# A change to a kernel

A Trainium2 kernel in Tile. Each change is traced through the code before it is run; then its result is given, and at the end why.

## The inputs

From the reference program:

~~~python
kernel_name = 'mk_conv_seq_d4_conv_nhwc256_5b2b37'
~~~

The reference program's inputs, by name, type and shape:

~~~text
x: float32 [4, 64, 256, 256]
L0_conv_z: float32 [1, 256, 33]
L0_conv_Xw1: float32 [33, 64]
L0_conv_Xb1: float32 [64]
L0_conv_Xw2: float32 [64, 64]
L0_conv_Xb2: float32 [64]
L0_conv_Xw3: float32 [64, 64]
L0_conv_Xb3: float32 [64]
L0_conv_Xwo: float32 [64, 64]
L0_conv_Xfreq: float32 [1, 64]
L0_conv_Yw1: float32 [33, 64]
L0_conv_Yb1: float32 [64]
L0_conv_Yw2: float32 [64, 64]
L0_conv_Yb2: float32 [64]
L0_conv_Yw3: float32 [64, 64]
L0_conv_Yb3: float32 [64]
L0_conv_Ywo: float32 [64, 64]
L0_conv_Yfreq: float32 [1, 64]
L0_conv_bias: float32 [64]
L1_conv_v: float32 [2, 1, 1, 256, 256]
L1_conv_conv_w: float32 [2, 64, 64]
L1_conv_tau: float32 [2, 1, 1, 256, 256]
L2_conv_z: float32 [1, 256, 33]
L2_conv_Xw1: float32 [33, 64]
L2_conv_Xb1: float32 [64]
L2_conv_Xw2: float32 [64, 64]
L2_conv_Xb2: float32 [64]
L2_conv_Xw3: float32 [64, 64]
L2_conv_Xb3: float32 [64]
L2_conv_Xwo: float32 [64, 64]
L2_conv_Xfreq: float32 [1, 64]
L2_conv_Yw1: float32 [33, 64]
L2_conv_Yb1: float32 [64]
L2_conv_Yw2: float32 [64, 64]
L2_conv_Yb2: float32 [64]
L2_conv_Yw3: float32 [64, 64]
L2_conv_Yb3: float32 [64]
L2_conv_Ywo: float32 [64, 64]
L2_conv_Yfreq: float32 [1, 64]
L2_conv_bias: float32 [64]
L3_conv_z: float32 [1, 256, 33]
L3_conv_Xw1: float32 [33, 64]
L3_conv_Xb1: float32 [64]
L3_conv_Xw2: float32 [64, 64]
L3_conv_Xb2: float32 [64]
L3_conv_Xw3: float32 [64, 64]
L3_conv_Xb3: float32 [64]
L3_conv_Xwo: float32 [64, 64]
L3_conv_Xfreq: float32 [1, 64]
L3_conv_Yw1: float32 [33, 64]
L3_conv_Yb1: float32 [64]
L3_conv_Yw2: float32 [64, 64]
L3_conv_Yb2: float32 [64]
L3_conv_Yw3: float32 [64, 64]
L3_conv_Yb3: float32 [64]
L3_conv_Ywo: float32 [64, 64]
L3_conv_Yfreq: float32 [1, 64]
L3_conv_bias: float32 [64]
~~~

## The kernel

This version passes the check below. Parts that the changes do not touch are left out, as marked.

~~~python
import math
from contextlib import ExitStack
import numpy as np
import concourse.bass as bass
import concourse.tile as tile
from concourse import mybir
from concourse._compat import with_exitstack
F32 = mybir.dt.float32
AF = mybir.ActivationFunctionType
ALU = mybir.AluOpType
PSUM = bass.MemoryType.PSUM
DRAM = bass.MemoryType.DRAM
P = 128
B, C, N = 4, 64, 256
ROW = 64
BLOCKS = N // ROW
HALF = N // 2
EMB, ORDER = 33, 64
CONV = ("L0_conv_", "L2_conv_", "L3_conv_")
NL = len(CONV)
PERIOD = N + ROW
ITEMS = 3
SPAN = ITEMS * PERIOD
REPEATS = 20
COPIES = 2 * REPEATS * ITEMS
FIRST = 4
GROUPS = 2
NB = B // GROUPS
CI = 4 // NB
M = CI * NB
ROUNDS = C // CI
HALVES = 2 * ROUNDS
STEPS = C
FULL = 2
A_PIECES = 2 * BLOCKS + 2
C_PIECES = 4 * BLOCKS + 2
AHEAD = 3
SHRINK = (1, 2, 3, 5, 6, 10, 11, 12, 14, 15)
W = 2 * N
PAIR = 2 * 2 * ROUNDS * NB * W + NB * W
IMAGES = (GROUPS, NB, ROUNDS, CI, BLOCKS, ROW, N)
TO_ROUNDS = (0, 2, 1, 5, 3, 4, 6)
INV_2PI = float(np.float32(1.0 / (2.0 * math.pi)))
ROUND = 12582912.0
C1 = 6.28125
C2 = float(np.float32(round((2.0 * math.pi - C1) * 2**21) / 2**21))
C3 = float(np.float32(2.0 * math.pi - C1 - C2))
PI = float(np.nextafter(np.float32(math.pi), np.float32(0.0)))
@with_exitstack
def conv_haar_kernel(
    ctx: ExitStack, tc: tile.TileContext, x, zT, w1, wbd, cols, wo, decay, wo_first, decay_first, bias, forward, inverse, wrow, pack, v, v_rows, out
):
    nc = tc.nc
    ctx.enter_context(tc.manual_schedule())
    const = ctx.enter_context(tc.tile_pool(name="const", bufs=1))
    dram = ctx.enter_context(tc.tile_pool(name="dram", bufs=1, space=DRAM))
    def coefficients(name):
        return dram.tile([CI, STEPS // 2, PAIR], F32, tag=name, name=name)
    coef = [coefficients(f"coef{g}") for g in range(GROUPS)]
    mixed = [coefficients(f"mixed{g}") for g in range(GROUPS)]
    unshrunk = coefficients("unshrunk")
    filt = [dram.tile([ROUNDS, 2, REPEATS, ITEMS, PERIOD], F32, tag=f"filt{l}", name=f"filt{l}") for l in range(NL)]
    def pool(name, bufs, stack=ctx, **kw):
        return stack.enter_context(tc.tile_pool(name=name, bufs=bufs, reuse_waits="tile", **kw))
    ac = pool("ac", 2)
    acps = pool("acps", 4, space=PSUM)
    def big(tag, name, bufs):
        return ac.tile([P, 2 * M, N], F32, tag=tag, name=name, bufs=bufs)
    def blocks(images):
        return images.rearrange("p (i k) j -> p i k j", i=2)
    rings = [acps]
    asked = [0]
    def banks(name):
        ring = rings[asked[0] % len(rings)]
        asked[0] += 1
        return [ring.tile([P, 2, N], F32, tag="ps", name=f"{name}_{r}") for r in range(2)]
    def load_x(t):
        grp, r = divmod(t, ROUNDS)
        xs = big("in", f"x_{t}", 3)
        n = CI if grp == 0 else 2 * M
        for k in range(0, 2 * M, n):
            nc.sync.dma_start(xs[:, k : k + n], x[grp, r, :, k : k + n])
        return xs
    def load_toeplitz(l, t):
        both = ac.tile([P, SPAN - ROW], F32, tag="toep", name=f"toep{l}_{t}", bufs=4)
        for r in range(2):
            start = filt[l].offset + (t % ROUNDS * 2 + r) * REPEATS * SPAN
            src = bass.AP(filt[l].tensor, start, [[SPAN - 4, 16], [SPAN - 1, 4], [1, SPAN - ROW]])
            nc.sync.dma_start(both[r * ROW : (r + 1) * ROW], src)
        return both
    early = ctx.enter_context(ExitStack())
    mp = early.enter_context(tc.tile_pool(name="mlp", bufs=1))
    mps = early.enter_context(tc.tile_pool(name="mlp_ps", bufs=2, space=PSUM))
    rings += [acps, pool("wide", 2, early, space=PSUM)]
    def constant(name, src, shape):
        t = mp.tile(shape, F32, tag=name, name=f"{name}_sb")
        nc.sync.dma_start(t, src)
        return t
    z_sb = constant("z", zT, [EMB, NL, N])
    w1_sb = constant("w1", w1, [EMB, NL, P])
    cols_sb = constant("cols", cols, [P, NL, 4])
    wbd_sb = [constant("wbd0", wbd[:, 0], [P, 2, P])]
# ... lines 103 to 106 left out
    def network(ls):
        n = len(ls)
        st = {}
        def part(name, width=N, bufs=1):
            return mp.tile([P, n, width], F32, tag=f"{name}{n}", name=f"{name}{ls[0]}", bufs=bufs)
        def product(d):
            ps = st["ps"] = mps.tile([P, n, N], F32, tag="ps", name=f"mlp_ps{ls[0]}{d}")
            for e, l in enumerate(ls):
                if d == 0:
                    nc.tensor.matmul(ps[:, e, :], w1_sb[:, l, :], z_sb[:, l, :], start=True, stop=True)
                else:
                    nc.tensor.matmul(ps[:, e, :], wbd_sb[l][:, d - 1, :], st["h"][:, e, :], start=True, stop=True)
        def shift(d):
            u, k, ps = part("u"), part("k"), st["ps"]
            for e, l in enumerate(ls):
                nc.vector.tensor_scalar(
                    u[:, e, :], ps[:, e, :], cols_sb[:, l, d : d + 1], cols_sb[:, l, 3:4], ALU.add, ALU.mult
                )
            st["u"], st["k"] = u, k
        def reduce(step):
            u, k = st["u"], st["k"]
            if step == 0:
                nc.vector.tensor_scalar(k, u, INV_2PI, ROUND, ALU.mult, ALU.add)
            elif step == 1:
                nc.vector.tensor_scalar(k, k, ROUND, None, ALU.subtract)
            elif step < 5:
                nc.vector.scalar_tensor_tensor(u, k, -(C1, C2, C3)[step - 2], u, ALU.mult, ALU.add)
            else:
                nc.vector.tensor_scalar(u, u, PI, -PI, ALU.min, ALU.max)
        def sine():
            st["h"] = part("h", bufs=2)
            nc.scalar.activation(st["h"], st["u"], AF.Sin)
        def repeated(r):
            ps = mps.tile([COPIES, N], F32, tag="ps", name=f"mlp_first{r}")
            nc.tensor.matmul(ps, wo_first_sb[:, r], st["h"][:, 0], start=True, stop=True)
            t = repeats[r]
            nc.vector.tensor_tensor(t[:, :N], ps, decay_first_sb[:, r], ALU.mult)
            nc.sync.dma_start(filt[0][r].rearrange("h c k e -> (h c k) e"), t)
        def last(e, k):
            l = ls[e]
            if k == 0:
                filters[l] = mp.tile([HALVES, ITEMS, PERIOD], F32, tag=f"padded{l}", name=f"padded{l}")
                nc.vector.memset(filters[l], 0.0)
            ps = st[l, k] = mps.tile([HALVES, N], F32, tag="ps", name=f"mlp_out{l}_{k}")
            nc.tensor.matmul(ps, wo_sb[:, l, k], st["h"][:, e, :], start=True, stop=True)
        def decayed(e, k):
            l = ls[e]
            nc.vector.tensor_tensor(filters[l][:, k, :N], st[l, k], decay_sb[:, k], ALU.mult)
        pieces = []
        for d in range(3):
            pieces += [lambda d=d: product(d), lambda d=d: shift(d), *(lambda k=k: reduce(k) for k in range(6)), sine]
        if ls == [0]:
            pieces += [lambda r=r: repeated(r) for r in range(2)]
            pieces += [lambda r=r: first_toep.append(load_toeplitz(0, r)) for r in range(2)]
            pieces += [lambda r=r: repeated(r) for r in range(2, FIRST)]
        ends = [(f, e, k) for e in range(n) for k in range(ITEMS) for f in (last, decayed)]
        return pieces + [lambda f=f, e=e, k=k: f(e, k) for f, e, k in ends]
    filters = {}
    first_toep = []
    repeats = [mp.tile([COPIES, PERIOD], F32, tag=f"first{r}", name=f"first{r}") for r in range(FIRST)]
    for t in repeats:
        nc.gpsimd.memset(t, 0.0)
    def spread(l, begin, end, parts):
        def put(copies):
            at = slice(2 * begin, 2 * end)
            src = filters[l][at].rearrange("p k e -> p (k e)").unsqueeze(1)
            to = filt[l].rearrange("t h c k e -> (t h) c (k e)")[at, copies]
            nc.sync.dma_start(to, src.to_broadcast([2 * (end - begin), copies.stop - copies.start, SPAN]))
        n = REPEATS // parts
        return [lambda c=c: put(slice(c * n, (c + 1) * n)) for c in range(parts)]
    first_x = [load_x(0)]
    forward_sb = const.tile([P, ROW], F32, tag="forward", name="forward_sb")
    nc.sync.dma_start(forward_sb, forward)
    inverse_sb = const.tile([P, ROW], F32, tag="inverse", name="inverse_sb")
    nc.sync.dma_start(inverse_sb, inverse)
    wrow_sb = const.tile([P, N], F32, tag="wrow", name="wrow_sb")
    nc.sync.dma_start(wrow_sb, wrow.partition_broadcast(P))
    bias_sb = const.tile([P, NL * C], F32, tag="bias", name="bias_sb")
    nc.sync.dma_start(bias_sb, bias.partition_broadcast(P))
    for p in network([0]):
        p()
    rest = []
    rest.append(lambda: wbd_sb.extend(constant(f"wbd{l}", wbd[:, l], [P, 2, P]) for l in (1, 2)))
    rest += network([1, 2])
    rest += spread(1, 0, ROUNDS, 10) + spread(2, 0, ROUNDS, 10)
    TILES = [(r, c) for r in range(2) for c in range(2)]
    def half(r):
        return slice(r * ROW, (r + 1) * ROW)
    def toeplitz(ps, data, t, j):
        for k in range(BLOCKS):
            for r, c in TILES:
                nc.tensor.matmul(
                    ps[r][half(c), j % 2, k * ROW :],
                    data[half(r), c, k, bass.ts(j, ROW)],
                    t(r, c)[:, : N - k * ROW],
                    start=k == 0,
                    stop=k == BLOCKS - 1,
                    tile_position=(r * ROW, c * ROW),
                )
    def haar(ps, pairs, matrix):
        for r, c in TILES:
            nc.tensor.matmul(
                ps[r][half(c)].rearrange("p h k -> p (h k)"),
                matrix[half(r)],
                pairs(r, c).rearrange("p h k -> p (h k)"),
                start=True,
                stop=True,
                tile_position=(r * ROW, c * ROW),
            )
    def filters_x(toep):
        return lambda r, c: toep[half(r), c * PERIOD : c * PERIOD + N]
    def filters_y(toep):
        return lambda r, c: toep[half(r), CI * PERIOD :]
    def forward_free(src, dst, name):
        cur, half = src, HALF
        whole = dst.rearrange("p n (k q) -> p n k q", k=BLOCKS)
        to = dst.rearrange("p n (k q) -> p (n k) q", k=BLOCKS)
        while half > 0:
            sums = nxt = None
            if half > 1:
                nxt = ac.tile([P, 2 * M, half], F32, tag=f"h{half}", name=f"{name}{half}", bufs=1)
# ... lines 228 to 244 left out
            half //= 2
    def diffs(src, half):
        if half < BLOCKS:
            return src.rearrange("p n (k q) -> p n k q", k=BLOCKS)[:, :, half : 2 * half, 0]
        m = half // BLOCKS
        return src.rearrange("p n (k q) -> p (n k) q", k=BLOCKS)[:, :, m : 2 * m]
    def scales(src):
        half = 2
        while half < N:
# ... lines 254 to 256 left out
    def inverse_free(src, dst, name, engine):
        blocks = src.rearrange("p n (k q) -> p n k q", k=BLOCKS)
        cur, half = blocks[:, :, 0:1, 0], 1
        while half < N:
            o = dst
            if half < HALF:
                o = ac.tile([P, 2 * M, 2 * half], F32, tag=f"h{2 * half}", name=f"{name}{2 * half}", bufs=1)
# ... lines 264 to 278 left out
    waiting = []
    def later(op):
        waiting.append(op)
    def flush():
        ops = list(waiting)
        waiting.clear()
        for op in ops:
            op()
    def run(ops, count):
        for _ in range(count):
            next(ops, None)
    def all_rows(grp_tile, r, images, joined):
        parts = images.rearrange("(m q) (h n) k -> q m h (n k)", q=2, h=2)
        n = NB * W
        pairs = []
        for q in range(2):
            for h in (slice(0, 2),) if joined else (slice(0, 1), slice(1, 2)):
                at = grp_tile.offset + ((h.start * 2 + q) * ROUNDS + r) * n
                rows = [[PAIR, P // 2], [2 * ROUNDS * n, h.stop - h.start], [1, n]]
                pairs.append((bass.AP(grp_tile.tensor, at, rows), parts[q][:, h]))
        return pairs
    def phase_a():
        total = GROUPS * ROUNDS
        st = [dict() for _ in range(total)]
        def filters(t):
            if t < total:
                st[t]["toep"] = first_toep[t] if t < len(first_toep) else load_toeplitz(0, t)
        def load(t):
            if t < total:
                st[t]["x"] = first_x[t] if t < len(first_x) else load_x(t)
        def rows(t, j):
            s = st[t]
            if j == 0:
                s["y"] = big("t0", f"ay_{t}", 2)
            if j % 2 == 0:
                s["ps"] = banks(f"a1ps{j}_{t}")
            toeplitz(s["ps"], blocks(s["x"]), filters_x(s["toep"]), j)
            if j % 2:
                for r, ps in enumerate(s["ps"]):
                    y = blocks(s["y"])[:, r, j - 1 : j + 1]
                    later(lambda y=y, ps=ps: nc.scalar.copy(y, ps))
        def columns(t, j):
            s = st[t]
            if j == 0:
                s["x1"] = big("m0", f"x1_{t}", 2)
            if j % 2 == 0:
                s["ps2"] = banks(f"a2ps{j}_{t}")
            toeplitz(s["ps2"], blocks(s["y"]), filters_y(s["toep"]), j)
            if j % 2:
                for e, ps in enumerate(s["ps2"]):
                    later(lambda e=e, ps=ps: residual(t, e, j, ps))
            if j == BLOCKS - 1:
                s["fw"] = big("m1", f"fw_{t}", 2)
                s["ops"] = forward_free(s["x1"], s["fw"], f"f{t}_")
        def residual(t, e, j, ps):
# ... lines 334 to 336 left out
            nc.vector.scalar_tensor_tensor(to, old, bias_sb[:, c : c + 1], ps, ALU.mult, ALU.add)
        def product(t, bp):
            s = st[t]
            if bp == 0:
                s["f"] = big("out", f"f_{t}", 2)
            two = banks(f"a3ps{bp}_{t}")
            fw = blocks(s["fw"])
            haar(two, lambda r, c: fw[half(r), c, 2 * bp : 2 * bp + 2], forward_sb)
            for b, ps in enumerate(two):
                f = s["f"][:, 4 * bp + 2 * b : 4 * bp + 2 * b + 2]
                w = wrow_sb.unsqueeze(1).to_broadcast([P, 2, N])
                later(lambda f=f, ps=ps, w=w: nc.vector.tensor_tensor(f, ps, w, ALU.mult))
        def store(t):
            for to, f in all_rows(coef[t // ROUNDS], t % ROUNDS, st[t]["f"], t >= ROUNDS):
                nc.sync.dma_start(to, f)
            st[t].clear()
        middle = BLOCKS + 2
        def piece(t, j):
            flush()
            if t == 0 and j == 0:
                filters(0)
                filters(1)
                load(0)
                load(1)
            if t == 0 and j < BLOCKS:
                copies[j]()
            if j == 2:
                filters(t + 2)
            if j < middle and 1 < t:
                run(st[t - 2]["ops"], 3 if j < BLOCKS else 2)
            if j < BLOCKS:
                if t < total:
                    rows(t, j)
            elif j < middle:
                if 2 < t:
                    product(t - 3, j - BLOCKS)
            elif 0 < t <= total:
                columns(t - 1, j - middle)
            if j == middle + 1 and t > 2:
                store(t - 3)
            if j == A_PIECES - 1:
                load(t + 2)
        copies = spread(0, FIRST, ROUNDS, BLOCKS)
        pieces = [lambda t=t, j=j: piece(t, j) for t in range(total) for j in range(A_PIECES)]
        last = [lambda: [piece(total, j) for j in range(BLOCKS + 1)]]
        last += [lambda j=j: piece(total, j) for j in range(BLOCKS + 1, A_PIECES)]
        last += [lambda bp=bp: (flush(), product(total - 2, bp)) for bp in range(2)]
        t = total - 1
        end = [lambda: (flush(), run(st[t]["ops"], 16), store(t - 1))]
        end += [lambda bp=bp: (flush(), product(t, bp)) for bp in range(2)]
        end.append(lambda: (flush(), store(t)))
        return pieces, last, end
    def phase_b(grp):
        units = 2 * STEPS
        mixers = []
        def raw(u):
            return grp == GROUPS - 1 and u % 2 == 1 and FULL <= u // 2 < STEPS
        st = [dict() for _ in range(STEPS)]
        un = [dict() for _ in range(units)]
        pieces = []
        def step_of(ap, s, images):
            n = NB * W
            at = ap.offset + s // 2 * PAIR + s % 2 * P // CI * n
            rows = bass.AP(ap.tensor, at, [[n, P // CI], [STEPS // 2 * PAIR, CI], [1, n]])
            return rows, images.rearrange("p b w -> p (b w)")
        def load_f(s):
            if s >= STEPS:
                return
            d = st[s]
            d["f"] = bp.tile([P, NB, W], F32, tag="ft", name=f"ft_{grp}_{s}", bufs=4)
            rows, f = step_of(coef[grp], s, d["f"])
            nc.sync.dma_start(f, rows)
        def load_v(s):
# ... lines 410 to 413 left out
            def fetch(first, count, tag):
                n = 2 * count * W
                t = bp.tile([P, count, 2, W], F32, tag=tag, name=f"{tag}_{grp}_{first}_{s}", bufs=3)
                at = v.offset + s * P * 4 * W + first * 2 * W
                nc.sync.dma_start(t.rearrange("p i k w -> p (i k w)"), bass.AP(v.tensor, at, [[4 * W, P], [1, n]]))
                d["v"] += [t[:, i, 0] for i in range(count)]
                d["tau"] += [t[:, i, 1] for i in range(count)]
            fetch(0, 2 if grp < GROUPS - 1 else 1, "v")
            if grp == GROUPS - 1 and not raw(2 * s + 1):
                fetch(1, 1, "raw")
        def four(name, at, b):
            tiles = [st[s][name] for s in range(2)]
            tiles.append(bp.tile([P, NB, W], F32, tag="m", name=f"spare_{name}_{grp}_{b}", bufs=3))
            return [t[at, b, bass.ts(h, N)] for t in tiles for h in range(2)]
        def join(image):
            a, b, c, d, t, u = four("f", half(image), image)
            op = nc.vector.tensor_tensor
            op(t, a, b, ALU.add)
            op(b, a, b, ALU.subtract)
            op(u, c, d, ALU.add)
# ... lines 434 to 438 left out
        def part():
# ... lines 440 to 447 left out
            op(d, b, d, ALU.subtract)
            op(b, t, u, ALU.subtract)
        def mix(u):
            s, i = divmod(u, 2)
            un[u]["f4"] = bps.tile([P, NB, W], F32, tag="f4", name=f"f4_{grp}_{u}", bufs=1)
            for b in range(NB):
                for r in range(2):
                    q = r ^ b
                    nc.tensor.matmul(
                        un[u]["f4"][half(q), b, :],
                        mixers[0][half(r), bass.ts(i, C)],
                        st[s]["f"][half(r), b],
                        start=True,
                        stop=True,
                        tile_position=(r * ROW, q * ROW),
                    )
        def both(u, name):
            return st[u // 2][name][u % 2].unsqueeze(1).to_broadcast([P, NB, W])
        def multiply(u):
            if raw(u):
                t = st[u // 2]["raw"] = bp.tile([P, NB, W], F32, tag="raw", name=f"raw_{grp}_{u}", bufs=3)
                nc.vector.tensor_copy(t, un[u]["f4"])
                return
            un[u]["x"] = bp.tile([P, NB, W], F32, tag="x", name=f"x_{grp}_{u}", bufs=2)
            nc.vector.tensor_tensor(un[u]["x"], un[u]["f4"], both(u, "v"), ALU.mult)
        def sign(u):
            if raw(u):
                return
            un[u]["m"] = bp.tile([P, NB, W], F32, tag="m", name=f"m_{grp}_{u}", bufs=3)
            nc.scalar.activation(un[u]["m"], un[u]["x"], AF.Sign)
        def magnitude(u):
            if raw(u):
                return
            un[u]["a"] = bps.tile([P, NB, W], F32, tag="a", name=f"a_{grp}_{u}", bufs=1)
            nc.scalar.activation(un[u]["a"], un[u]["x"], AF.Abs)
        def less(u):
            if raw(u):
                return
            nc.vector.tensor_tensor(un[u]["a"], un[u]["a"], both(u, "tau"), ALU.subtract)
        def threshold(u):
            if raw(u):
                return
            nc.vector.scalar_tensor_tensor(un[u]["m"], un[u]["a"], 0.0, un[u]["m"], ALU.max, ALU.mult)
        def exchange(s):
            st[s]["other"] = bp.tile([P, W], F32, tag="other", name=f"other_{grp}_{s}", bufs=2)
            for q in range(2):
                nc.scalar.copy(st[s]["other"][half(q)], st[s]["f"][half(1 - q), 1])
        def add(u):
            s, i = divmod(u, 2)
            if raw(u):
                un[u].clear()
                return
            m = un[u]["m"]
            if i:
                nc.gpsimd.tensor_tensor(st[s]["g"], st[s]["g"], m, ALU.add)
            else:
                g = st[s]["g"] = bp.tile([P, NB, W], F32, tag="gt", name=f"gt_{grp}_{s}", bufs=3)
                nc.gpsimd.tensor_tensor(g[:, 0], m[:, 0], st[s]["f"][:, 0], ALU.add)
                nc.gpsimd.tensor_tensor(g[:, 1], m[:, 1], st[s]["other"], ALU.add)
            un[u].clear()
        def store(s):
            to, g = step_of(mixed[grp], s, st[s]["g"])
            nc.sync.dma_start(to, g)
            st[s].clear()
        def store_raw(s):
            if s < FULL:
                t = st[s]["raw"] = bp.tile([P, NB, W], F32, tag="raw", name=f"none_{grp}_{s}", bufs=3)
                nc.gpsimd.memset(t, 0.0)
            to, g = step_of(unshrunk, s, st[s]["raw"])
            nc.sync.dma_start(to, g)
        def piece(u, j):
            s, i = divmod(u, 2)
            if j == 0:
                if u < units:
                    multiply(u)
                if 0 < u <= units:
                    less(u - 1)
                if 1 < u <= units + 1:
                    add(u - 2)
                if i == 0 and s == 3:
                    part()
                    store(0)
                    store(1)
                if i == 0 and s > 3 and not raw(2 * s - 3):
                    store(s - 2)
                if i and raw(2 * s - 1):
                    store(s - 1)
            elif j == 1:
                if u + 1 < units:
                    mix(u + 1)
                if u < units:
                    sign(u)
                if i and s < STEPS and grp == GROUPS - 1:
                    store_raw(s)
                if 0 < u <= units:
                    threshold(u - 1)
                if i == 0 and s > 0:
                    load_v(s + 2)
                    load_f(s + 3)
            else:
                if u < units:
                    magnitude(u)
                if i == 0 and s < STEPS:
                    exchange(s)
        def start():
            mixers.append(bp.tile([P, P], F32, tag="mix", name=f"mix_{grp}", bufs=1))
            nc.sync.dma_start(mixers[0], pack)
            for s in range(4):
                load_f(s)
            for s in range(3):
                load_v(s)
        pieces += [start] + [lambda: None] * 10 + [lambda: [join(b) for b in range(NB)], lambda: mix(0)]
        for u in range(units + 2):
            for j in range(3):
                pieces.append(lambda u=u, j=j: piece(u, j))
        pieces.append(lambda: piece(units + 2, 0))
        return pieces
    def phase_c():
        total = GROUPS * ROUNDS
        alone = total - ROUNDS
        st = [dict() for _ in range(total)]
        def load(t):
            if t >= total:
                return
            st[t]["g"] = big("in", f"g_{t}", 3)
            st[t]["scales"] = scales(st[t]["g"])
            for rows, g in all_rows(mixed[t // ROUNDS], t % ROUNDS, st[t]["g"], False):
                nc.sync.dma_start(g, rows)
        def load_raw(t):
            if alone <= t < total:
                r = st[t]["raw"] = late["sb"].tile([P, 2 * M, N], F32, tag="raw", name=f"raw_{t}", bufs=2)
                for rows, to in all_rows(unshrunk, t % ROUNDS, r, False):
                    nc.sync.dma_start(to, rows)
        def load_rows():
            late["rows"] = late["sb"].tile([P, 2, 2, W], F32, tag="rows", name="rows")
# ... lines 583 to 588 left out
        def shrink(t, k):
# ... lines 590 to 592 left out
            def split(name, h):
                return s[name].rearrange("p (s b h) k -> p s b (h k)", s=2, b=NB)[:, h]
            def rows(k, h):
                return late["rows"][:, k, h].unsqueeze(1).to_broadcast([P, NB, W])
            h, op = divmod(SHRINK.index(k), 5) if k in SHRINK else (0, -1)
            if op == 0:
                if h == 0:
                    s["shrunk"] = late["sb"].tile([P, 2 * M, N], F32, tag="shrunk", name=f"shrunk_{t}", bufs=2)
                s["x"] = late["ps"].tile([P, NB, W], F32, tag="x", name=f"x_{t}_{h}")
# ... lines 602 to 611 left out
        def scaled(t, count):
            if count and 1 < t < total:
                run(st[t]["scales"], count)
        def filters(t, l):
            if t < total:
                st[t]["toep", l] = load_toeplitz(l, t)
# ... lines 618 to 626 left out
        def step(t, count):
            if t < total:
                run(st[t]["ops"], count)
        def product(t, h):
            if t >= total:
                return
            s = st[t]
            if h == 0:
                s["y"] = big("m1", f"z_{t}", 2)
            two = banks(f"c0ps{h}_{t}")
            ci = s["ci"].rearrange("p (s b h) k -> p s b h k", s=2, b=2)
            haar(two, lambda r, c: ci[half(r), h, c], inverse_sb)
            for e, ps in enumerate(two):
                z = blocks(s["y"])[:, e, 2 * h : 2 * h + 2]
                copy = nc.vector.tensor_copy if e and t >= alone else nc.scalar.copy
                later(lambda z=z, ps=ps, copy=copy: copy(z, ps))
        def rows(t, l, j):
            s = st[t]
            if j == 0:
                s["half", l] = big("t0", f"ch{l}_{t}", 2)
            if j % 2 == 0:
                s["ps", l] = banks(f"c{l}r{j}_{t}")
            toeplitz(s["ps", l], blocks(s["y"]), filters_x(s["toep", l]), j)
            if j % 2:
                for r, ps in enumerate(s["ps", l]):
                    y = blocks(s["half", l])[:, r, j - 1 : j + 1]
                    later(lambda y=y, ps=ps: nc.scalar.copy(y, ps))
        def columns(t, l, j):
            s = st[t]
            if j == 0:
                s["new"] = big("out", f"o_{t}", 2) if l == 2 else big("m0", f"cy_{t}", 2)
            if j % 2 == 0:
                s["ps", l] = banks(f"c{l}c{j}_{t}")
            toeplitz(s["ps", l], blocks(s["half", l]), filters_y(s["toep", l]), j)
            if j % 2:
                new, old = blocks(s["new"]), blocks(s["y"])
                for e, ps in enumerate(s["ps", l]):
                    later(lambda e=e, ps=ps: residual(t, l, e, j, new, old, ps))
            if j == BLOCKS - 1:
                s["y"] = s["new"]
        def residual(t, l, e, j, new, old, ps):
# ... lines 668 to 670 left out
            if l == 2 and t == total - 1:
                nc.sync.dma_start(blocks(out[t // ROUNDS, t % ROUNDS])[:, e, j - 1 : j + 1], to)
        def store(t):
            if t < total - 1:
                n = 2 * CI if t < alone else CI
                for k in range(0, 2 * M, n):
                    nc.sync.dma_start(out[t // ROUNDS, t % ROUNDS][:, k : k + n], st[t]["y"][:, k : k + n])
            st[t].clear()
        R1, C2, R2, C1 = 0, BLOCKS + 1, 2 * BLOCKS + 1, 3 * BLOCKS + 2
        def piece(t, j):
            flush()
            if j == 0:
                if t == 0:
                    load(2)
                sums(t + 2)
            if j == (BLOCKS if t == 0 else 1):
                load(t + 3)
            if j == 2:
                filters(t + 1, 1)
            if j == C2 + BLOCKS + 1 and t > 1:
                store(t - 2)
            if j == R2 + BLOCKS:
                filters(t, 2)
            first = t == alone - AHEAD
            if t >= alone - AHEAD:
                if j == 0 and first:
                    load_raw(alone)
                    load_rows()
                if j == 2 and first:
                    scale_rows()
                if j == BLOCKS + 1:
                    load_raw(t + AHEAD + 1)
                shrink(t + AHEAD, j - 2 * first)
            if R1 <= j < R1 + BLOCKS:
                if t < total:
                    rows(t, 1, j - R1)
            elif C2 <= j < C2 + BLOCKS:
                if 1 < t:
                    columns(t - 2, 2, j - C2)
            elif R2 <= j < R2 + BLOCKS:
                if 0 < t <= total:
                    rows(t - 1, 2, j - R2)
            elif j >= C1:
                if t < total:
                    columns(t, 1, j - C1)
            else:
                product(t + 1, int(j > BLOCKS))
            if t == 0:
                scaled(3, 2 * (2 * BLOCKS <= j < C1))
                scaled(2, int(j > 0))
            else:
                scaled(t + 3, {8: 3, 9: 2, 15: 1, 16: 1}.get(j, 0))
            if j > 0:
                step(t + 2, 1)
        def start():
            load(0)
            load(1)
            filters(0, 1)
            sums(0)
            sums(1)
        before = [start] + [lambda t=t: step(t, 4) for t in range(2) for _ in range(4)]
        haar_first = [lambda h=h: (flush(), product(0, h)) for h in range(2)]
        pieces = [lambda t=t, j=j: piece(t, j) for t in range(total + 2) for j in range(C_PIECES)]
        pieces.append(lambda: (flush(), store(total - 1)))
        return before, haar_first, pieces
    def beside(main, side, lead, tail, weights=(1,)):
        weights = [weights[k % len(weights)] for k in range(len(main))]
        all_of = sum(weights[lead : len(main) - tail])
        done = 0
        for k, p in enumerate(main):
            p()
            want = len(side) * sum(weights[lead : k + 1]) // max(1, all_of)
            for q in side[done:want]:
                q()
            done = max(done, want)
    late = {}
    (a, a_last, a_end), (c_before, c_first, c) = phase_a(), phase_c()
    cut_a, cut_c = (ROUNDS + 2) * A_PIECES + BLOCKS + 4, (ROUNDS - AHEAD) * C_PIECES
    beside(a[:cut_a], rest, 2, 3 * A_PIECES)
    early.close()
    rings[:] = [acps]
    during = ctx.enter_context(ExitStack())
    bp = pool("b", 2, during)
    bps = pool("bps", 2, during, space=PSUM)
    beside(a[cut_a : -2 * A_PIECES], phase_b(0), 2, 0)
    a, head = a[-2 * A_PIECES :], A_PIECES + BLOCKS
    beside(a[:head], c_before[:1], A_PIECES - 1, 0)
    beside(a[head:], c_before[1:5], 0, 2)
    beside(a_last, c_before[5:], 0, 5)
    during.close()
    bp = pool("b2", 2, during)
    bps = pool("bps2", 2, during, space=PSUM)
    mid = 3 * BLOCKS + 2
    main = c_first + a_end[:1] + c[:BLOCKS] + c[mid:C_PIECES] + a_end[1:] + c[BLOCKS:mid] + c[C_PIECES:cut_c]
    beside(main, phase_b(1), len(c_first) + len(a_end) + 2 * BLOCKS, 0)
    during.close()
    rings[:] = [acps, acps, pool("wide2", 2, space=PSUM)]
    late["sb"] = pool("late", 1)
    late["ps"] = pool("late_ps", 1, space=PSUM)
    beside(c[cut_c:], [], 0, 0)
def _haar(n):
    m = np.eye(n)
# ... lines 773 to 780 left out
    at = np.zeros((BLOCKS, ROW), np.int64)
    for k in range(BLOCKS):
        at[k, 0] = k
# ... lines 784 to 787 left out
def _decay():
    t = np.linspace(0.0, 1.0, N, dtype=np.float32)[None, :]
    deltas = np.linspace(math.log(0.01) / 1.5, math.log(0.01) / 0.3, C, dtype=np.float32)[:, None]
    d = np.exp(-t * np.abs(deltas)).astype(np.float32)
    return np.concatenate([d, d / np.float32(2 * N)], axis=0)
def _blocks(a, b):
    m = np.zeros((2 * ORDER, 2 * ORDER), np.float32)
    m[:ORDER, :ORDER] = a
    m[ORDER:, ORDER:] = b
    return m
def kernel(**inputs):
# ... lines 799 to 807 left out
    def by_block(name):
        return ordered(name)[1].reshape(BLOCKS, ROW, N).transpose(1, 0, 2).reshape(ROW, BLOCKS * N)
    def by_row(name):
        m = ordered(name)
        m = m.reshape(2, 2, 2, ROW // 2, 2, N).transpose(3, 1, 4, 0, 2, 5)
        return m.reshape(STEPS, 2, 2, W)
    signs = np.sign(full)[order][:ROW, :ROW]
    signs[0] = 1.0
    scaled = signs * w[order][:ROW, None] / math.sqrt(N)
    signs = signs * w[order][:ROW, None]
    pack = a["L1_conv_conv_w"].transpose(2, 0, 1).reshape(C, P)
    v = np.stack([by_row("v"), by_row("tau")], axis=3)
    filters = [[[r * CI, r * CI + 1, C + r * CI + h] for h in range(2)] for r in range(ROUNDS)]
    filters = np.array(filters).reshape(HALVES, ITEMS)
    first = np.repeat(filters.reshape(ROUNDS, 2, 1, ITEMS)[:FIRST], REPEATS, axis=2).reshape(FIRST, COPIES)
    wo = [_blocks(a[p + "Xwo"], a[p + "Ywo"]) for p in CONV]
    arrays = {
        "x": f(a["x"].reshape(IMAGES).transpose(TO_ROUNDS).reshape(GROUPS, ROUNDS, P, CI * BLOCKS, N)),
        "zT": f(np.stack([a[p + "z"].reshape(N, EMB).T for p in CONV], axis=1)),
        "w1": f(np.stack([np.concatenate([a[p + "Xw1"], a[p + "Yw1"]], axis=1) for p in CONV], axis=1)),
        "wbd": f(
            np.stack(
                [np.stack([_blocks(a[p + "X" + w], a[p + "Y" + w]) for w in ("w2", "w3")], axis=1) for p in CONV],
                axis=1,
            )
        ),
        "cols": f(
            np.stack(
# ... lines 836 to 841 left out
                ],
                axis=1,
            )
        ),
        "wo": f(np.stack([w[:, filters.T] for w in wo], axis=1)),
        "decay": f(_decay()[filters]),
        "wo_first": f(np.stack([wo[0][:, c] for c in first], axis=1)),
        "decay_first": f(np.stack([_decay()[c] for c in first], axis=1)),
        "bias": f(np.concatenate([a[p + "bias"] for p in CONV])),
        "forward": f(np.concatenate([signs.T, signs.T[:, np.arange(ROW) ^ 1]]).astype(np.float32)),
        "inverse": f(np.concatenate([scaled] * 2).astype(np.float32)),
        "wrow": f(w[order].astype(np.float32)),
        "pack": f(np.concatenate([pack, pack])),
        "v": f(np.repeat(v[:, :, None], C, axis=2)),
        "v_rows": f(np.stack([by_block("v"), by_block("tau")], axis=1)),
    }
    nc = bacc.Bacc("TRN2", target_bir_lowering=False, num_devices=1)
    args = [
        nc.dram_tensor(f"in_{n}", m.shape, mybir.dt.from_np(m.dtype), kind="ExternalInput").ap()
        for n, m in arrays.items()
    ]
    args.append(nc.dram_tensor("out", arrays["x"].shape, F32, kind="ExternalOutput").ap())
# ... lines 864 to 869 left out
~~~

## The check

Each version is built for the chip and then run in the instruction-level simulator with its race detector on. The run must end, and the outputs must be finite and agree with the reference within bounds. A version can fail by a data race, a semaphore race, a deadlock, NaN or inf, wrong values, a read of memory that it has not written, or a refusal by the build. The simulator fills memory that was never written with NaN and refuses most reads of bytes that still belong to an earlier tile. Tile gives a tile its slot at its first write; tiles of one tag take their slots in the order in which the code first writes them, while other ready work may be reordered; a deadlock over slots is found when the kernel is built. The race detector takes semaphore waits and drains, with what follows from them, as order. Queue order serves between TensorE's matmuls and transposes, except in the row-tile case below; on another engine it does not order a compute instruction's write after an earlier compute instruction's read, whatever the distance. It also counts as data races, when nothing orders them, two engines on one PSUM bank and 32-partition quadrant, reads included; two matmuls from different row tiles of one tiling mode into one bank and quadrant; and two Pool instructions in which different Q7 cores both read or both write the same 16 partitions, the cores being counted from each operand's start partition. A wait on an engine's compute instruction covers its earlier compute instructions. Most reads of SBUF or PSUM bytes last written under another tensor's name are refused, padding included.

## Change 1, to the kernel above

~~~diff
--- before.py
+++ after.py
@@ -48,7 +48,7 @@
 PI = float(np.nextafter(np.float32(math.pi), np.float32(0.0)))
 @with_exitstack
 def conv_haar_kernel(
-    ctx: ExitStack, tc: tile.TileContext, x, zT, w1, wbd, cols, wo, decay, wo_first, decay_first, bias, forward, inverse, wrow, pack, v, v_rows, out
+    ctx: ExitStack, tc: tile.TileContext, x, zT, w1, wbd, cols, wo, decay, wo_first, decay_first, bias, bias_pairs, forward, folds, inverse, wrow, pack, v, v_rows, out
 ):
     nc = tc.nc
     ctx.enter_context(tc.manual_schedule())
@@ -77,7 +77,7 @@
     def load_x(t):
         grp, r = divmod(t, ROUNDS)
         xs = big("in", f"x_{t}", 3)
-        n = CI if grp == 0 else 2 * M
+        n = CI if grp == 0 else M
         for k in range(0, 2 * M, n):
             nc.sync.dma_start(xs[:, k : k + n], x[grp, r, :, k : k + n])
         return xs
@@ -88,6 +88,15 @@
             src = bass.AP(filt[l].tensor, start, [[SPAN - 4, 16], [SPAN - 1, 4], [1, SPAN - ROW]])
             nc.sync.dma_start(both[r * ROW : (r + 1) * ROW], src)
         return both
+    def load_hankel(t):
+        rows = ac.tile([P, SPAN - ROW], F32, tag="toep", name=f"hankel_{t}", bufs=4)
+        for r in range(2):
+            start = filt[0].offset + (t % ROUNDS * 2 + r) * REPEATS * SPAN + PERIOD - ROW + 1
+            src = bass.AP(filt[0].tensor, start, [[SPAN + 4, 16], [SPAN + 1, 4], [1, PERIOD + N]])
+            nc.sync.dma_start(rows[half(r), : PERIOD + N], src)
+        return rows
+    middle = ctx.enter_context(ExitStack())
+    fp = pool("fold", 1, middle)
     early = ctx.enter_context(ExitStack())
     mp = early.enter_context(tc.tile_pool(name="mlp", bufs=1))
     mps = early.enter_context(tc.tile_pool(name="mlp_ps", bufs=2, space=PSUM))
@@ -183,9 +192,14 @@
     nc.sync.dma_start(wrow_sb, wrow.partition_broadcast(P))
     bias_sb = const.tile([P, NL * C], F32, tag="bias", name="bias_sb")
     nc.sync.dma_start(bias_sb, bias.partition_broadcast(P))
+    folds_sb = fp.tile([P, 2, 2, ROW], F32, tag="folds", name="folds_sb")
+    pairs_sb = fp.tile([P, ROUNDS], F32, tag="pairs", name="pairs_sb")
     for p in network([0]):
         p()
-    rest = []
+    def load_folds():
+        nc.sync.dma_start(folds_sb, folds)
+        nc.sync.dma_start(pairs_sb, bias_pairs)
+    rest = [load_folds]
     rest.append(lambda: wbd_sb.extend(constant(f"wbd{l}", wbd[:, l], [P, 2, P]) for l in (1, 2)))
     rest += network([1, 2])
     rest += spread(1, 0, ROUNDS, 10) + spread(2, 0, ROUNDS, 10)
@@ -203,10 +217,10 @@
                     stop=k == BLOCKS - 1,
                     tile_position=(r * ROW, c * ROW),
                 )
-    def haar(ps, pairs, matrix):
+    def haar(ps, pairs, matrix, crossed=False):
         for r, c in TILES:
             nc.tensor.matmul(
-                ps[r][half(c)].rearrange("p h k -> p (h k)"),
+                ps[r ^ c if crossed else r][half(c)].rearrange("p h k -> p (h k)"),
                 matrix[half(r)],
                 pairs(r, c).rearrange("p h k -> p (h k)"),
                 start=True,
@@ -214,7 +228,7 @@
                 tile_position=(r * ROW, c * ROW),
             )
     def filters_x(toep):
-        return lambda r, c: toep[half(r), c * PERIOD : c * PERIOD + N]
+        return lambda r, c: toep[half(r), (r == c) * PERIOD : (r == c) * PERIOD + N]
     def filters_y(toep):
         return lambda r, c: toep[half(r), CI * PERIOD :]
     def forward_free(src, dst, name):
@@ -300,9 +314,14 @@
     def phase_a():
         total = GROUPS * ROUNDS
         st = [dict() for _ in range(total)]
+        def folded(t):
+            return ROUNDS <= t < total
         def filters(t):
             if t < total:
-                st[t]["toep"] = first_toep[t] if t < len(first_toep) else load_toeplitz(0, t)
+                if folded(t):
+                    st[t]["hankel"] = load_hankel(t)
+                else:
+                    st[t]["toep"] = first_toep[t] if t < len(first_toep) else load_toeplitz(0, t)
         def load(t):
             if t < total:
                 st[t]["x"] = first_x[t] if t < len(first_x) else load_x(t)
@@ -312,12 +331,98 @@
                 s["y"] = big("t0", f"ay_{t}", 2)
             if j % 2 == 0:
                 s["ps"] = banks(f"a1ps{j}_{t}")
-            toeplitz(s["ps"], blocks(s["x"]), filters_x(s["toep"]), j)
+            x_of = (lambda r, c: s["fold"][half(r), c]) if folded(t) else filters_x(s["toep"])
+            toeplitz(s["ps"], blocks(s["x"]), x_of, j)
             if j % 2:
                 for r, ps in enumerate(s["ps"]):
                     y = blocks(s["y"])[:, r, j - 1 : j + 1]
                     later(lambda y=y, ps=ps: nc.scalar.copy(y, ps))
+            if j % 2 and folded(t):
+                plain(t, j)
+        def fold(t):
+            s = st[t]
+            s["fold"] = fp.tile([P, 3, N], F32, tag="fold", name=f"fold_{t}", bufs=3)
+            two = banks(f"foldps_{t}")
+            for k in range(BLOCKS):
+                for i in range(2):
+                    for r, c in TILES:
+                        if i and r != c:
+                            continue
+                        nc.tensor.matmul(
+                            two[i][half(c), 0 if i else r, bass.ts(k, ROW)],
+                            s["hankel"][half(r), i * PERIOD + k * ROW : i * PERIOD + (k + 1) * ROW],
+                            folds_sb[half(r), 0, 0 if i else c],
+                            start=True,
+                            stop=True,
+                            tile_position=(r * ROW, c * ROW),
+                        )
+            s["bias"] = fp.tile([P, ROW], F32, tag="bh", name=f"bh_{t}", bufs=2)
+            at = t % ROUNDS
+            def evacuate():
+                nc.scalar.copy(s["fold"][:, :2], two[0])
+                nc.vector.tensor_copy(s["fold"][:, 2], two[1][:, 0])
+                nc.vector.tensor_scalar(s["bias"], folds_sb[:, 1, 0], pairs_sb[:, at : at + 1], None, ALU.mult)
+            later(evacuate)
+        def plain(t, j):
+            s = st[t]
+            if j == 1:
+                s["u"] = big("t1" if t < ROUNDS + 2 else "m1", f"u_{t}", 2)
+            two = banks(f"u{j}ps_{t}")
+            data = blocks(s["x"])
+            for i in range(2):
+                for k in range(BLOCKS):
+                    for r, c in TILES:
+                        nc.tensor.matmul(
+                            two[r][half(c), i, bass.ts(k, ROW)],
+                            data[half(r), c, k, bass.ts(j - 1 + i, ROW)],
+                            folds_sb[half(r), 1, r],
+                            start=True,
+                            stop=True,
+                            tile_position=(r * ROW, c * ROW),
+                        )
+            for r, ps in enumerate(two):
+                u = blocks(s["u"])[:, r, j - 1 : j + 1]
+                later(lambda u=u, ps=ps: nc.scalar.copy(u, ps))
+        def both_axes(t, j):
+            s = st[t]
+            if j == 0:
+                s["f"] = big("out", f"f_{t}", 2)
+            if j % 2 == 0:
+                s["ps2"] = banks(f"a2ps{j}_{t}")
+            for name in ("y", "u"):
+                data = blocks(s[name])
+                for k in range(BLOCKS):
+                    for r, c in TILES:
+                        q = r ^ c
+                        whole = name == "y"
+                        nc.tensor.matmul(
+                            s["ps2"][c][half(q), j % 2, k * ROW : N if whole else (k + 1) * ROW],
+                            data[half(r), c, k, bass.ts(j, ROW)],
+                            s["fold"][half(r), 2, : N - k * ROW] if whole else s["bias"][half(r)],
+                            start=whole and k == 0,
+                            stop=not whole and k == BLOCKS - 1,
+                            tile_position=(r * ROW, q * ROW),
+                        )
+            if j % 2:
+                for b, ps in enumerate(s["ps2"]):
+                    f = s["f"][:, 2 * (j - 1) + 2 * b : 2 * (j - 1) + 2 * b + 2]
+                    copy = nc.vector.tensor_copy if b else nc.scalar.copy
+                    later(lambda f=f, ps=ps, copy=copy: copy(f, ps))
+        def join_blocks(t):
+            f = st[t]["f"].rearrange("p n (k q) -> p n k q", k=BLOCKS)[:, :, :, 0]
+            tmp = fp.tile([P, 2 * M, BLOCKS], F32, tag="jt", name=f"jt_{t}", bufs=1)
+            pair = f.rearrange("p n (t q) -> p n t q", q=2)
+            even, odd = pair[:, :, :, 0], pair[:, :, :, 1]
+            op = nc.gpsimd.tensor_tensor
+            op(tmp[:, :, 0:2], even, odd, ALU.add)
+            op(tmp[:, :, 2:4], even, odd, ALU.subtract)
+            nc.gpsimd.tensor_scalar(f[:, :, 2:4], tmp[:, :, 2:4], math.sqrt(2.0), None, ALU.mult)
+            op(f[:, :, 0], tmp[:, :, 0], tmp[:, :, 1], ALU.add)
+            op(f[:, :, 1], tmp[:, :, 0], tmp[:, :, 1], ALU.subtract)
         def columns(t, j):
+            if folded(t):
+                both_axes(t, j)
+                return
             s = st[t]
             if j == 0:
                 s["x1"] = big("m0", f"x1_{t}", 2)
@@ -350,7 +455,7 @@
             for to, f in all_rows(coef[t // ROUNDS], t % ROUNDS, st[t]["f"], t >= ROUNDS):
                 nc.sync.dma_start(to, f)
             st[t].clear()
-        middle = BLOCKS + 2
+        half_way = BLOCKS + 2
         def piece(t, j):
             flush()
             if t == 0 and j == 0:
@@ -362,33 +467,35 @@
                 copies[j]()
             if j == 2:
                 filters(t + 2)
-            if j < middle and 1 < t:
+            if j < half_way and 1 < t <= ROUNDS + 1:
                 run(st[t - 2]["ops"], 3 if j < BLOCKS else 2)
+            if j == 1 and folded(t - 2):
+                join_blocks(t - 2)
+            if j == 3 and folded(t - 2):
+                store(t - 2)
             if j < BLOCKS:
                 if t < total:
                     rows(t, j)
-            elif j < middle:
-                if 2 < t:
+            elif j < half_way:
+                if 2 < t <= ROUNDS + 2:
                     product(t - 3, j - BLOCKS)
+                if j == BLOCKS + 1 and folded(t + 1):
+                    fold(t + 1)
             elif 0 < t <= total:
-                columns(t - 1, j - middle)
-            if j == middle + 1 and t > 2:
+                columns(t - 1, j - half_way)
+            if j == half_way + 1 and 2 < t <= ROUNDS + 2:
                 store(t - 3)
             if j == A_PIECES - 1:
                 load(t + 2)
         copies = spread(0, FIRST, ROUNDS, BLOCKS)
         pieces = [lambda t=t, j=j: piece(t, j) for t in range(total) for j in range(A_PIECES)]
-        last = [lambda: [piece(total, j) for j in range(BLOCKS + 1)]]
-        last += [lambda j=j: piece(total, j) for j in range(BLOCKS + 1, A_PIECES)]
-        last += [lambda bp=bp: (flush(), product(total - 2, bp)) for bp in range(2)]
-        t = total - 1
-        end = [lambda: (flush(), run(st[t]["ops"], 16), store(t - 1))]
-        end += [lambda bp=bp: (flush(), product(t, bp)) for bp in range(2)]
-        end.append(lambda: (flush(), store(t)))
-        return pieces, last, end
+        last = [lambda: [piece(total, j) for j in range(half_way)]]
+        last += [lambda j=j: piece(total, j) for j in range(half_way, A_PIECES)]
+        last.append(lambda: (flush(), join_blocks(total - 1), store(total - 1)))
+        return pieces, last
     def phase_b(grp):
         units = 2 * STEPS
-        mixers = []
+        mixers, xs = [], []
         def raw(u):
             return grp == GROUPS - 1 and u % 2 == 1 and FULL <= u // 2 < STEPS
         st = [dict() for _ in range(STEPS)]
@@ -418,8 +525,8 @@
                 nc.sync.dma_start(t.rearrange("p i k w -> p (i k w)"), bass.AP(v.tensor, at, [[4 * W, P], [1, n]]))
                 d["v"] += [t[:, i, 0] for i in range(count)]
                 d["tau"] += [t[:, i, 1] for i in range(count)]
-            fetch(0, 2 if grp < GROUPS - 1 else 1, "v")
-            if grp == GROUPS - 1 and not raw(2 * s + 1):
+            fetch(0, 1, "v")
+            if not raw(2 * s + 1):
                 fetch(1, 1, "raw")
         def four(name, at, b):
             tiles = [st[s][name] for s in range(2)]
@@ -455,7 +562,7 @@
                     q = r ^ b
                     nc.tensor.matmul(
                         un[u]["f4"][half(q), b, :],
-                        mixers[0][half(r), bass.ts(i, C)],
+                        mixers[0][half(r), b * grp, bass.ts(i, C)],
                         st[s]["f"][half(r), b],
                         start=True,
                         stop=True,
@@ -468,7 +575,10 @@
                 t = st[u // 2]["raw"] = bp.tile([P, NB, W], F32, tag="raw", name=f"raw_{grp}_{u}", bufs=3)
                 nc.vector.tensor_copy(t, un[u]["f4"])
                 return
-            un[u]["x"] = bp.tile([P, NB, W], F32, tag="x", name=f"x_{grp}_{u}", bufs=2)
+            if grp == 0:
+                un[u]["x"] = xs[0][:, u % 2]
+            else:
+                un[u]["x"] = bp.tile([P, NB, W], F32, tag="x", name=f"x_{grp}_{u}", bufs=2)
             nc.vector.tensor_tensor(un[u]["x"], un[u]["f4"], both(u, "v"), ALU.mult)
         def sign(u):
             if raw(u):
@@ -550,8 +660,10 @@
                 if i == 0 and s < STEPS:
                     exchange(s)
         def start():
-            mixers.append(bp.tile([P, P], F32, tag="mix", name=f"mix_{grp}", bufs=1))
-            nc.sync.dma_start(mixers[0], pack)
+            mixers.append(bp.tile([P, 1 + grp, P], F32, tag="mix", name=f"mix_{grp}", bufs=1))
+            nc.sync.dma_start(mixers[0], pack[:, : 1 + grp])
+            if grp == 0:
+                xs.append(big("m0", "products", 2).rearrange("p (u b h) k -> p u b (h k)", u=2, b=NB))
             for s in range(4):
                 load_f(s)
             for s in range(3):
@@ -635,7 +747,7 @@
                 s["y"] = big("m1", f"z_{t}", 2)
             two = banks(f"c0ps{h}_{t}")
             ci = s["ci"].rearrange("p (s b h) k -> p s b h k", s=2, b=2)
-            haar(two, lambda r, c: ci[half(r), h, c], inverse_sb)
+            haar(two, lambda r, c: ci[half(r), h, c], inverse_sb, t >= alone)
             for e, ps in enumerate(two):
                 z = blocks(s["y"])[:, e, 2 * h : 2 * h + 2]
                 copy = nc.vector.tensor_copy if e and t >= alone else nc.scalar.copy
@@ -744,7 +856,7 @@
                 q()
             done = max(done, want)
     late = {}
-    (a, a_last, a_end), (c_before, c_first, c) = phase_a(), phase_c()
+    (a, a_last), (c_before, c_first, c) = phase_a(), phase_c()
     cut_a, cut_c = (ROUNDS + 2) * A_PIECES + BLOCKS + 4, (ROUNDS - AHEAD) * C_PIECES
     beside(a[:cut_a], rest, 2, 3 * A_PIECES)
     early.close()
@@ -758,11 +870,12 @@
     beside(a[head:], c_before[1:5], 0, 2)
     beside(a_last, c_before[5:], 0, 5)
     during.close()
+    middle.close()
     bp = pool("b2", 2, during)
     bps = pool("bps2", 2, during, space=PSUM)
     mid = 3 * BLOCKS + 2
-    main = c_first + a_end[:1] + c[:BLOCKS] + c[mid:C_PIECES] + a_end[1:] + c[BLOCKS:mid] + c[C_PIECES:cut_c]
-    beside(main, phase_b(1), len(c_first) + len(a_end) + 2 * BLOCKS, 0)
+    main = c_first + c[:BLOCKS] + c[mid:C_PIECES] + c[BLOCKS:mid] + c[C_PIECES:cut_c]
+    beside(main, phase_b(1), len(c_first) + 2 * BLOCKS, 0)
     during.close()
     rings[:] = [acps, acps, pool("wide2", 2, space=PSUM)]
     late["sb"] = pool("late", 1)
@@ -815,14 +928,22 @@
     signs[0] = 1.0
     scaled = signs * w[order][:ROW, None] / math.sqrt(N)
     signs = signs * w[order][:ROW, None]
-    pack = a["L1_conv_conv_w"].transpose(2, 0, 1).reshape(C, P)
+    pack = a["L1_conv_conv_w"].transpose(2, 0, 1)
+    swap = np.arange(C) ^ 1
+    pack = np.stack([pack, pack[swap][:, :, swap]], axis=1).reshape(C, 2, P)
+    x = a["x"].reshape(IMAGES).transpose(TO_ROUNDS)
+    x = x.reshape(GROUPS, -1, ROW, CI * BLOCKS * BLOCKS, ROW)
+    x = np.stack([x[0], x[1][:, ::-1, :, ::-1]])
+    fold = np.stack([signs.T, signs.T[:, np.arange(ROW) ^ 1]], axis=1)
+    fold = np.stack([fold, fold[::-1]], axis=1).astype(np.float32)
+    bias = a["L0_conv_bias"].reshape(ROUNDS, CI).T
     v = np.stack([by_row("v"), by_row("tau")], axis=3)
-    filters = [[[r * CI, r * CI + 1, C + r * CI + h] for h in range(2)] for r in range(ROUNDS)]
+    filters = [[[r * CI + 1 - h, r * CI + h, C + r * CI + h] for h in range(2)] for r in range(ROUNDS)]
     filters = np.array(filters).reshape(HALVES, ITEMS)
     first = np.repeat(filters.reshape(ROUNDS, 2, 1, ITEMS)[:FIRST], REPEATS, axis=2).reshape(FIRST, COPIES)
     wo = [_blocks(a[p + "Xwo"], a[p + "Ywo"]) for p in CONV]
     arrays = {
-        "x": f(a["x"].reshape(IMAGES).transpose(TO_ROUNDS).reshape(GROUPS, ROUNDS, P, CI * BLOCKS, N)),
+        "x": f(x.reshape(GROUPS, ROUNDS, P, CI * BLOCKS, N)),
         "zT": f(np.stack([a[p + "z"].reshape(N, EMB).T for p in CONV], axis=1)),
         "w1": f(np.stack([np.concatenate([a[p + "Xw1"], a[p + "Yw1"]], axis=1) for p in CONV], axis=1)),
         "wbd": f(
@@ -848,7 +969,9 @@
         "wo_first": f(np.stack([wo[0][:, c] for c in first], axis=1)),
         "decay_first": f(np.stack([_decay()[c] for c in first], axis=1)),
         "bias": f(np.concatenate([a[p + "bias"] for p in CONV])),
+        "bias_pairs": f(np.repeat(bias, ROW, axis=0)),
         "forward": f(np.concatenate([signs.T, signs.T[:, np.arange(ROW) ^ 1]]).astype(np.float32)),
+        "folds": f(np.concatenate([fold, fold])),
         "inverse": f(np.concatenate([scaled] * 2).astype(np.float32)),
         "wrow": f(w[order].astype(np.float32)),
         "pack": f(np.concatenate([pack, pack])),
~~~

### Trace

1. The diff in order.
- Signature: new DRAM inputs `bias_pairs` and `folds`.
- `load_x`: group 1 now uses two DMAs, with n = M = 4.
- `load_hankel`: new DMAs into tag "toep" (4 slots).
- `middle`, `fp`: new SBUF pool "fold", with `folds_sb`, `pairs_sb` and `load_folds`.
- `haar`: optional bank index `r ^ c`.
- `filters_x`: offset `(r == c) * PERIOD`.
- `phase_a`: `folded`, `fold`, `plain`, `both_axes`, `join_blocks`; PSUM tag "ps", SBUF tags "fold", "bh", "jt", "t1", "m1", "out".
- `piece`: new schedule, `half_way`; `a_end` is gone.
- `phase_b`: `fetch` per image, mixer of shape [P, 1+grp, P], `xs` in tag "m0".
- `phase_c`: crossed `haar` for t >= alone.
- Main: `middle.close()`, shorter `main`.
- Host: flipped x, swapped pack, `fold`, new filter order.

2. Constants. NB = 2, CI = 2, M = 4, ROUNDS = 32, `total` = 64, PERIOD = 320, SPAN = 960, A_PIECES = 10, `half_way` = 6. `folded(t)` holds for 32 <= t < 64. `cut_a` = 34*10 + 8 = 348, so the first folded rounds run while "wide" is still in `rings`.

3. `load_x`: n = 4, k = 0, 4 covers all eight blocks of `xs`. The names and the "in" slot do not change, so all bytes read are written.

4. `load_hankel(32)` is issued at t = 30, j = 2. It starts 320 - 64 + 1 = 257 past the filter and steps [964, 16], [961, 4]. The last row starts at 15*964 + 3*961 + 257 = 17600 and runs 576 elements, to 18176, below 20*960 = 19200. Only the first 576 of 896 columns are written. Does `fold` read beyond? The largest slice end is 320 + 4*64 = 576. Closed by `i * PERIOD + (k + 1) * ROW`. The call to `half` resolves when called, after its definition.

5. `folds_sb` and `pairs_sb` are filled by `load_folds`, the first entry in `rest`. As the first entry, `load_folds` runs at t = 0, and the first `fold` is issued at t = 31, j = 5, so the writes precede the reads in the code and Tile adds the wait.

6. `fold(32)`, PSUM. `two = banks(...)` gives two tiles [P, 2, 256] of fp32, 2 KiB each, so one bank each. The destination is `two[i][half(c), 0 if i else r, bass.ts(k, ROW)]` with `tile_position=(r * ROW, c * ROW)`. By hand for i = 0, k = 0:
- (r, c) = (0, 0): row tile 0, bank `two[0]`, partitions 0-63, columns 0-63.
- (0, 1): row tile 0, bank `two[0]`, partitions 64-127, columns 0-63.
- (1, 0): row tile 64, bank `two[0]`, partitions 0-63, columns 256-319.
- (1, 1): row tile 64, bank `two[0]`, partitions 64-127, columns 256-319.
Do (0, 0) and (1, 0) share a bank and quadrant? Both write quadrants 0 and 1 of `two[0]`; only the columns differ.

7. Does anything order that pair? Both are TensorE instructions with different row tiles, and queue order does not serve across row tiles. The Trainium skill's PSUM page states that different row tiles may not access one PSUM bank at the same time and that software must keep them apart; it measured the collision for one bank and quadrant, or silently wrong sums for small outputs. Distinct columns do not help, since the rule is by bank and quadrant. The code has no wait between the four `nc.tensor.matmul` calls: no other engine touches `two` until `later(evacuate)` is flushed. The first k = 0 group already has the conflict, and k = 1, 2, 3 repeat it. For i = 1 the line `if i and r != c: continue` leaves (0, 0) and (1, 1), on separate halves, which is clean. The finding is a cross-row-tile bank conflict in `two[0]`.

8. Is this also how the older code writes? `toeplitz` and the uncrossed `haar` index the bank by `ps[r]`, one per row tile, so the older code separates what `fold` joins.

9. `plain`: `two[r][half(c), i, ...]`, bank by r, so row tiles are apart. `both_axes`: bank c, half q = r ^ c. For c = 0, r = 0 writes half 0 and r = 1 writes half 1; for c = 1, r = 0 writes half 1 and r = 1 writes half 0. The quadrants never coincide. Crossed `haar`: bank 0 takes (0, 0) and (1, 1), bank 1 takes (0, 1) and (1, 0), each with distinct halves. Closed by the index lines.

10. Accumulation in `both_axes`: `start` for "y", k = 0 spans columns 0-255 of row j % 2, then later blocks add. Both j values share a bank; the j = 1 `start` clears bits of the j = 0 group after that group is finished. No partial sum is lost.

11. PSUM slots. After `early.close()`, "ps" has four. At t = 34, j = 5, `product(31)` takes two and `fold(35)` two; the preceding pair's evacuation is emitted by `flush()` first. No wait cycle is seen.

12. SBUF slots. "out": f_32 is stored at t = 34, j = 3, and f_33 is first written by the flush at j = 8. f_31 is stored at j = 7, before f_34. "m1": u_34 replaces fw_30, last read at t = 33; u_35 replaces fw_31, last read at t = 34. "m0" for `xs` is asked at t = 34, after the last x1 (t = 31) was consumed by the `run` at t = 33. These close. "t1" users in omitted lines are not visible.

13. `join_blocks` on Pool works on SBUF with every operand on all 128 partitions, so each core keeps its own 16. `xs[0][:, u % 2]` is reused after two units, as the two "x" slots were. `middle.close()` follows `during.close()`, which opened later, so the pools close in stack order.

14. The space total cannot be formed, as omitted lines allocate; the fold pool adds roughly 11 KiB. The host arithmetic has omitted parts too. Neither shows a fault in the printed lines.

15. Forecast. The conflict of steps 6 and 7 stands in every folded round, first at `fold(32)`, with no event that separates the row tiles on any schedule. The race detector should report matmuls (0, 0) and (1, 0) writing one bank and quadrant. No earlier printed fault outranks it.

Verdict before the run: it fails with a data race (chance of passing: 4 in 100).

### Result

The version deadlocked.

~~~text
DeadlockException: Deadlock detected!
Tile bh_36_7743 (needed by I-7746, InstTensorScalarPtr from kernel.py::364) is waiting for a slot of tag 'bh' of pool 'fold' (bufs=2); all of that tag's slots are held by bh_34_7028, bh_35_7377.
If the tiles on a line above must be live at the same time, raise bufs= for their tag or give some of them another tag.
  line 987, in kernel: with tile.TileContext(nc) as tc:
~~~

## Trying a fix

The build stops because `bh_36` needs a slot of tag `bh` (bufs=2) while `bh_34` and `bh_35` hold both. `fold(36)` is called at piece (35, 5), so `evacuate` writes `bh_36` in the flush of (35, 6). `both_axes(34, 0)` to `both_axes(34, 3)` read `bh_34` at (35, 6) to (35, 9), after that flush; `bh_35` is read a round later. Three are live. The line `s["bias"] = fp.tile(...)` in `fold` set this off. A repair can be a third slot or a later write. The operands need no PSUM, so the write moves to `plain` at j = 1: (36, 1) follows the last read of `bh_34`, without more SBUF. The bank conflict of steps 6 and 7 would show next, so `two` is indexed by row tile.

~~~diff
--- before.py
+++ after.py
@@ -350,5 +350,5 @@
                             continue
                         nc.tensor.matmul(
-                            two[i][half(c), 0 if i else r, bass.ts(k, ROW)],
+                            two[r][half(c), i, bass.ts(k, ROW)],
                             s["hankel"][half(r), i * PERIOD + k * ROW : i * PERIOD + (k + 1) * ROW],
                             folds_sb[half(r), 0, 0 if i else c],
@@ -357,10 +357,8 @@
                             tile_position=(r * ROW, c * ROW),
                         )
-            s["bias"] = fp.tile([P, ROW], F32, tag="bh", name=f"bh_{t}", bufs=2)
-            at = t % ROUNDS
             def evacuate():
-                nc.scalar.copy(s["fold"][:, :2], two[0])
-                nc.vector.tensor_copy(s["fold"][:, 2], two[1][:, 0])
-                nc.vector.tensor_scalar(s["bias"], folds_sb[:, 1, 0], pairs_sb[:, at : at + 1], None, ALU.mult)
+                for r, copy in enumerate((nc.scalar.copy, nc.vector.tensor_copy)):
+                    copy(s["fold"][:, r], two[r][:, 0])
+                    copy(s["fold"][half(r), 2], two[r][half(r), 1])
             later(evacuate)
         def plain(t, j):
@@ -368,4 +366,7 @@
             if j == 1:
                 s["u"] = big("t1" if t < ROUNDS + 2 else "m1", f"u_{t}", 2)
+                s["bias"] = fp.tile([P, ROW], F32, tag="bh", name=f"bh_{t}", bufs=2)
+                at = t % ROUNDS
+                nc.vector.tensor_scalar(s["bias"], folds_sb[:, 1, 0], pairs_sb[:, at : at + 1], None, ALU.mult)
             two = banks(f"u{j}ps_{t}")
             data = blocks(s["x"])
~~~

Each `bh` tile is now first written after the one two rounds older was last read, so two slots suffice and SBUF does not grow. In `fold`, bank `two[r]` receives only row tile r, and each bank is evacuated by one engine, so no row tiles meet there. The new layout must put every piece back where `rows` and `both_axes` expect it, which the four copies do. The left-out users of `t1`, the total space and the host arithmetic remain the main risks. Chance of passing: 77 in 100.

The patched version passed the check.

The run confirms that the slot deadlock is gone; the patched version was not run on a chip. The patch cures it by moving the bias write, and gives up no part of the change, though `evacuate` now makes four copies. `bufs=3` for `bh` was another place, at 256 bytes more per partition. "would show next" is unproven: no run reached the bank conflict, and the `two[r]` hunk was not tested alone.

## Why change 1 failed

The rule is in the check: a first write waits for a slot, so the last use that frees it must not wait, through any chain of engine queues, for that write. By the arithmetic of `beside` (404 side pieces over 270), `join` and `mix(0)` follow `piece(35, 8)`. `join` queues behind the blocked bias write on VectorE, `mix(0)` waits for `join`, whose output it reads, and `both_axes(34, 3)` queues behind `mix(0)` on TensorE. Earlier rounds lacked that link, since `phase_b(0)` had not begun. Before the change, `bh` did not exist.

On a chip. The build stops while the instructions are being ordered, so no program exists and nothing reaches a chip.

The trace in hindsight. Step 12 counted "out", "m1" and "m0" but never "bh", a tag that step 1 had listed, and step 11 closed with "No wait cycle is seen" after looking only at PSUM. Setting the j = 6 flush against `columns(t - 1, j - half_way)` at j = 6 to 9 shows the overlap. Following the Vector and TensorE queues through `join` and `mix(0)` then shows the cycle, which the try's cause left out: earlier rounds had the same overlap and got their slots.

Step 12 also places `xs` at t = 34; `beside` runs `start` after `piece(35, 0)`. Step 1 calls the new `fetch` "per image"; each call loads the tables of one unit, which `both` broadcasts over the NB images. Step 11 counts `piece(34, 5)` as after `early.close()`, but that call comes just before `piece(34, 8)`, so "wide" is still in `rings` there.

Steps 6 and 7 found two row tiles writing one bank and quadrant in `two[0]`. No run tested this, since the build stopped first. The patched version does not have it, because it writes `two[r][half(c), i, bass.ts(k, ROW)]`. Step 15 ranked that race first, although a slot deadlock stops the build before the race detector starts.

To carry over. When a change adds a tile tag, or moves a tile's first write or last use, count the tiles live at each first write against `bufs`. Where they exceed it and `tc.manual_schedule()` fixes the order, as here, follow the engine queues from the waiting write to the last use that frees a slot, including work interleaved from another phase.
